# A change to a kernel

A Trainium2 kernel in Tile for eight cores. Each change is traced through the code before it is run; then its result is given, and at the end why.

## The inputs

From the reference program:

~~~python
kernel_name = 'mk_decoder_postln_d1_seqx_r8_6158b8'
~~~

The reference program's inputs, by name, type and shape, before any split over the cores:

~~~text
x: bfloat16 [32, 64, 128]
ctx_1024: bfloat16 [32, 64, 128]
L0_attn_in_proj_w: bfloat16 [384, 128]
L0_attn_in_proj_b: bfloat16 [384]
L0_attn_out_proj_w: bfloat16 [128, 128]
L0_attn_out_proj_b: bfloat16 [128]
L0_xattn_Wq: bfloat16 [128, 128]
L0_xattn_bq: bfloat16 [128]
L0_xattn_Wk: bfloat16 [128, 128]
L0_xattn_bk: bfloat16 [128]
L0_xattn_Wv: bfloat16 [128, 128]
L0_xattn_bv: bfloat16 [128]
L0_xattn_Wo: bfloat16 [128, 128]
L0_xattn_bo: bfloat16 [128]
L0_ffn_sW1: bfloat16 [1, 128, 512]
L0_ffn_sb1: bfloat16 [1, 512]
L0_ffn_sW2: bfloat16 [1, 512, 128]
L0_ffn_sb2: bfloat16 [1, 128]
L0_ffn_rW1: bfloat16 [15, 128, 256]
L0_ffn_rb1: bfloat16 [15, 256]
L0_ffn_rW2: bfloat16 [15, 256, 128]
L0_ffn_rb2: bfloat16 [15, 128]
L0_ffn_gW: bfloat16 [128, 15]
L0_ffn_gb: bfloat16 [15]
~~~

## The kernel

This version passes the check below. Lines that stand in the diff are not repeated here, as marked.

~~~python
from concourse import mybir
import numpy as np
import ml_dtypes
AF = mybir.ActivationFunctionType
ALU = mybir.AluOpType
AX = mybir.AxisListType
BF = mybir.dt.bfloat16
F32 = mybir.dt.float32
EPS = 1e-5
def input_shard_spec():
    ax = ("core_a", "core_b", "hbm")
    return {"x": (None, ax, None), "ctx_1024": (ax, None, None)}
# ... lines 13 to 411 stand in the diff
~~~

## The check

Each version is built for the chip and then run in the instruction-level simulator with its race detector on. The run must end, and the outputs must be finite and agree with the reference within bounds. A version can fail by a data race, a semaphore race, a deadlock, NaN or inf, wrong values, a read of memory that it has not written, or a refusal by the build. The simulator fills memory that was never written with NaN and refuses most reads of bytes that still belong to an earlier tile. Tile gives a tile its slot at its first write; tiles of one tag take their slots in the order in which the code first writes them, while other ready work may be reordered; a deadlock over slots is found when the kernel is built.

## Change 1, to the kernel above

~~~diff
--- before.py
+++ after.py
@@ -13,399 +13,443 @@
 def _consts():
     p = np.arange(128)
     ident = np.eye(128)
-    negi = -np.eye(128)
     maskq = ((p[:, None] % 32) // 8 == np.arange(4)[None, :]).astype(np.float64)
-    selq = (p[:, None] % 32 == np.arange(32)[None, :]).astype(np.float64)
-    mask2 = (p[:, None] // 32 == np.arange(4)[None, :]).astype(np.float64)
     sel = np.zeros((128, 8, 32))
     for g in range(4):
         for b in range(8):
             sel[32 * g + b, b, :] = -1.0
-    parts = [ident, negi, maskq, selq, mask2, sel.reshape(128, 256), 2.0 * ident]
+    res = np.eye(128)
+    res[0:127, 127] = -1.0
+    res[127, :] = 0.0
+    parts = [ident, maskq, -ident, sel.reshape(128, 256), res, 2.0 * res]
     return np.concatenate(parts, axis=1).astype(ml_dtypes.bfloat16)
 def kernel(tc, ins, outs):
+    with tc.manual_schedule():
+        _body(tc, ins, outs)
+def _body(tc, ins, outs):
     nc = tc.nc
     out = outs[0]
-    MM = nc.tensor.matmul
+    V, A, G, SP = nc.vector, nc.scalar, nc.gpsimd, nc.sync
     def mm(o, l, r, start=True, stop=True, tp=None):
-        return MM(o, lhsT=l, rhs=r, start=start, stop=stop, skip_group_check=True, tile_position=tp)
-    cnp = _consts()
-    cd = nc.inline_tensor(cnp, name="kconsts")
+        return nc.tensor.matmul(o, lhsT=l, rhs=r, start=start, stop=stop, skip_group_check=True, tile_position=tp)
+    T = nc.tensor.transpose
+    cd = nc.inline_tensor(_consts(), name="kconsts")
     with tc.sbuf_pool(name="sb", bufs=1) as pool, tc.psum_pool(name="ps", bufs=1) as pp:
         def sb(name, shape, dt=BF):
             return pool.tile(shape, dt, name=name)
         def ps(name, shape, bank, dt=F32):
             return pp.tile(shape, dt, name=name, offset=2048 * bank)
-        nc.scalar.preload_act_table_set("natural_log_exp_and_others")
         xs = sb("xs", [128, 2, 128])
         xv = ins["x"].rearrange("s (t b) e -> t b s e", t=2)
-        for t in range(2):
-            nc.sync.dma_start(out=xs[:, t, :], in_=xv[t])
-        ct = sb("ct", [128, cnp.shape[1]])
-        nc.scalar.dma_start(out=ct[:], in_=cd[:, :])
+        ct = sb("ct", [128, 516])
         ws = sb("ws", [128, 3, 128])
-        nc.sync.dma_start(out=ws[:], in_=ins["L0_attn_in_proj_w"].rearrange("(k p) i -> p k i", p=128))
         inb = sb("inb", [1, 384])
-        nc.scalar.dma_start(out=inb[:], in_=ins["L0_attn_in_proj_b"][:].unsqueeze(0))
         cs = sb("cs", [128, 2, 128])
-        nc.sync.dma_start(out=cs[:], in_=ins["ctx_1024"].rearrange("n t e -> (n t) e").rearrange("(t p) e -> p t e", p=128))
         wos = sb("wos", [128, 128])
-        nc.sync.dma_start(out=wos[:], in_=ins["L0_attn_out_proj_w"][:, :])
+        wx = sb("wx", [128, 2, 128])
+        NW = 512 + 3840
+        W = sb("W", [128, NW + 144])
+        Wb = sb("Wb", [128, NW + 144])
+        bxt = sb("bxt", [16, 2, 4, 32])
+        wop = sb("wop", [128, 4, 128])
+        res = sb("res", [128, 2, 128])
         ob = sb("ob", [1, 128])
-        nc.gpsimd.dma_start(out=ob[:], in_=ins["L0_attn_out_proj_b"][:].unsqueeze(0))
-        wx = sb("wx", [128, 3, 128])
-        for i, k in enumerate(("q", "k", "v")):
-            nc.sync.dma_start(out=wx[:, i, :], in_=ins["L0_xattn_W" + k][:, :])
-        bxt = sb("bxt", [16, 3, 4, 32])
-        nc.vector.memset(bxt[:], 0.0)
-        for i, k in enumerate(("q", "k", "v")):
+        rb2 = sb("rb2", [15, 128])
+        w2s = sb("w2s", [128, 4, 128])
+        w2r = sb("w2r", [128, 15, 2, 128])
+        A.dma_start(out=ct[:], in_=cd[:, 0:516])
+        for t in range(2):
+            SP.dma_start(out=xs[:, t, :], in_=xv[t])
+        A.dma_start(out=inb[:], in_=ins["L0_attn_in_proj_b"][:].unsqueeze(0))
+        A.preload_act_table_set("natural_log_exp_and_others")
+        SP.dma_start(out=ws[:], in_=ins["L0_attn_in_proj_w"].rearrange("(k p) i -> p k i", p=128))
+        SP.dma_start(out=wos[:], in_=ins["L0_attn_out_proj_w"][:, :])
+        SP.dma_start(out=cs[:], in_=ins["ctx_1024"].rearrange("n t e -> (n t) e").rearrange("(t p) e -> p t e", p=128))
+        for i, k in enumerate(("k", "v")):
+            SP.dma_start(out=wx[:, i, :], in_=ins["L0_xattn_W" + k][:, :])
+        SP.dma_start(out=W[0:127, NW + 16:NW + 144], in_=ins["L0_xattn_Wq"][0:127, :])
+        SP.dma_start(out=Wb[0:127, NW + 16:NW + 144], in_=ins["L0_xattn_Wq"][127:128, :].to_broadcast([127, 128]))
+        SP.dma_start(out=W[0:127, 0:512], in_=ins["L0_ffn_sW1"][0, 0:127, :])
+        SP.dma_start(out=Wb[0:127, 0:512], in_=ins["L0_ffn_sW1"][0, 127:128, :].to_broadcast([127, 512]))
+        for e0, e1 in ((0, 7), (7, 15)):
+            c = slice(512 + 256 * e0, 512 + 256 * e1)
+            n = e1 - e0
+            SP.dma_start(out=W[0:127, c].rearrange("d (e f) -> d e f", e=n),
+                         in_=ins["L0_ffn_rW1"][e0:e1, 0:127, :].rearrange("e d f -> d e f"))
+            SP.dma_start(out=Wb[0:127, c].rearrange("d (e f) -> d e f", e=n),
+                         in_=ins["L0_ffn_rW1"][e0:e1, 127:128, :].rearrange("e d f -> d e f").to_broadcast([127, n, 256]))
+        SP.dma_start(out=w2s[:], in_=ins["L0_ffn_sW2"][0].rearrange("(p k) d -> p k d", k=4))
+        SP.dma_start(out=w2r[:], in_=ins["L0_ffn_rW2"].rearrange("e (p j) d -> p e j d", j=2))
+        ones = sb("ones", [1, 256])
+        V.memset(ones[:], 1.0)
+        epst = sb("epst", [128, 1], F32)
+        V.memset(epst[:], EPS)
+        mhalf = sb("mhalf", [128, 1], F32)
+        V.memset(mhalf[:], -0.5)
+        nm = sb("nm", [128, 4, 32])
+        V.memset(nm[:], 0.0)
+        vX = sb("vX", [128, 2, 4, 4, 9])
+        V.memset(vX[:, :, :, :, 8:9], 1.0)
+        x1n = sb("x1n", [128, 2, 128])
+        V.memset(x1n[:, :, 127:128], 1.0)
+        x2n = [sb(f"x2n{p}", [128, 128]) for p in range(2)]
+        for p in range(2):
+            V.memset(x2n[p][:, 127:128], 1.0)
+        V.memset(bxt[:], 0.0)
+        G.memset(wop[:], 0.0)
+        G.dma_start(out=ob[:], in_=ins["L0_attn_out_proj_b"][:].unsqueeze(0))
+        G.dma_start(out=W[127:128, NW + 16:NW + 144], in_=ins["L0_xattn_bq"][:].unsqueeze(0))
+        for i, k in enumerate(("k", "v")):
             src = ins["L0_xattn_b" + k].rearrange("(c d) -> c d", d=8)
-            nc.gpsimd.dma_start(out=bxt[:, i, :, 0:8], in_=src.unsqueeze(1).to_broadcast([16, 4, 8]))
-        wop = sb("wop", [128, 4, 128])
-        nc.gpsimd.memset(wop[:], 0.0)
+            G.dma_start(out=bxt[:, i, :, 0:8], in_=src.unsqueeze(1).to_broadcast([16, 4, 8]))
+        G.dma_start(out=res[0:127], in_=cd[0:127, 516:772].rearrange("p (a c) -> p a c", a=2))
+        G.dma_start(out=res[127:128, 0, :], in_=ins["L0_xattn_bo"][:].unsqueeze(0))
+        G.dma_start(out=res[127:128, 1, :], in_=ins["L0_ffn_sb2"][:, :])
         wo4 = ins["L0_xattn_Wo"].rearrange("(g c d) e -> g d c e", g=4, c=4)
         for g in range(4):
-            nc.gpsimd.dma_start(out=wop[32 * g:32 * g + 8, :, :], in_=wo4[g])
-        xbo = sb("xbo", [1, 128])
-        nc.gpsimd.dma_start(out=xbo[:], in_=ins["L0_xattn_bo"][:].unsqueeze(0))
-        gw = sb("gw", [128, 15])
-        nc.gpsimd.dma_start(out=gw[:], in_=ins["L0_ffn_gW"][:, :])
-        gb = sb("gb", [1, 15])
-        nc.gpsimd.dma_start(out=gb[:], in_=ins["L0_ffn_gb"][:].unsqueeze(0))
-        sb1 = sb("sb1", [1, 512])
-        nc.gpsimd.dma_start(out=sb1[:], in_=ins["L0_ffn_sb1"][:, :])
-        rb1 = sb("rb1", [1, 15 * 256])
-        nc.gpsimd.dma_start(out=rb1[:], in_=ins["L0_ffn_rb1"].rearrange("e f -> (e f)").unsqueeze(0))
-        sb2 = sb("sb2", [1, 128])
-        nc.gpsimd.dma_start(out=sb2[:], in_=ins["L0_ffn_sb2"][:, :])
-        rb2 = sb("rb2", [15, 128])
-        nc.gpsimd.dma_start(out=rb2[:], in_=ins["L0_ffn_rb2"][:, :])
-        w1s = sb("w1s", [128, 512])
-        nc.sync.dma_start(out=w1s[:], in_=ins["L0_ffn_sW1"][0])
-        w1r = sb("w1r", [128, 15, 256])
-        w2s = sb("w2s", [128, 4, 128])
-        w2r = sb("w2r", [128, 15, 2, 128])
-        nc.sync.dma_start(out=w1r[:], in_=ins["L0_ffn_rW1"].rearrange("e d f -> d e f"))
-        nc.sync.dma_start(out=w2s[:], in_=ins["L0_ffn_sW2"][0].rearrange("(p k) d -> p k d", k=4))
-        nc.sync.dma_start(out=w2r[:], in_=ins["L0_ffn_rW2"].rearrange("e (p j) d -> p e j d", j=2))
+            G.dma_start(out=wop[32 * g:32 * g + 8, :, :], in_=wo4[g])
+        G.dma_start(out=W[0:127, NW:NW + 15], in_=ins["L0_ffn_gW"][0:127, :])
+        G.dma_start(out=Wb[0:127, NW:NW + 15], in_=ins["L0_ffn_gW"][127:128, :].to_broadcast([127, 15]))
+        G.dma_start(out=W[127:128, NW:NW + 15], in_=ins["L0_ffn_gb"][:].unsqueeze(0))
+        G.dma_start(out=W[127:128, 0:512], in_=ins["L0_ffn_sb1"][:, :])
+        G.dma_start(out=W[127:128, 512:NW], in_=ins["L0_ffn_rb1"].rearrange("e f -> (e f)").unsqueeze(0))
+        G.dma_start(out=rb2[:], in_=ins["L0_ffn_rb2"][:, :])
+        def fold(a, b):
+            V.tensor_tensor(W[0:127, a:b], W[0:127, a:b], Wb[0:127, a:b], ALU.subtract)
         ident = ct[:, 0:128]
-        negi = ct[:, 128:256]
-        maskq = ct[:, 256:260]
-        selq = ct[:, 260:292]
-        mask2 = ct[:, 292:296]
-        sel = ct[:, 296:552]
-        ident2 = ct[:, 552:680]
-        ones = sb("ones", [1, 512])
-        nc.vector.memset(ones[:], 1.0)
+        maskq = ct[:, 128:132]
+        negi = ct[:, 132:260]
+        sel = ct[:, 260:516]
         maskf = sb("maskf", [128, 4], F32)
-        nc.vector.tensor_copy(maskf[:], maskq)
-        epst = sb("epst", [128, 1], F32)
-        nc.vector.memset(epst[:], EPS)
-        mhalf = sb("mhalf", [128, 1], F32)
-        nc.vector.memset(mhalf[:], -0.5)
-        pxT = ps("pxT", [128, 256], 4, BF)
-        for t in range(2):
-            nc.tensor.transpose(pxT[:, 128 * t:128 * t + 128], xs[:, t, :], ident)
+        V.tensor_copy(maskf[:], maskq)
         xT = sb("xT", [128, 256])
-        nc.vector.tensor_copy(xT[:], pxT[:])
-        pwT = ps("pwT", [128, 3, 128], 5, BF)
-        for k in range(3):
-            nc.tensor.transpose(pwT[:, k, :], ws[:, k, :], ident)
+        for t in range(2):
+            pxT = ps(f"pxT{t}", [128, 128], 4 if t == 0 else 2, BF)
+            T(pxT[:], xs[:, t, :], ident)
+            V.tensor_copy(xT[:, 128 * t:128 * t + 128], pxT[:])
+        pwT = ps("pwT", [128, 2, 128], 5, BF)
+        pwV = ps("pwV", [128, 128], 3, BF)
+        for k in range(2):
+            T(pwT[:, k, :], ws[:, k, :], ident)
+        T(pwV[:], ws[:, 2, :], ident)
         wT = sb("wT", [128, 3, 128])
-        nc.scalar.copy(wT[:], pwT[:])
+        A.copy(wT[:, 0:2], pwT[:])
+        V.tensor_copy(wT[:, 2], pwV[:])
         pQ = ps("pQ", [128, 256], 6)
-        mm(pQ[:], wT[:, 0, :], xT[:], stop=False)
-        mm(pQ[:], inb[:, 0:128], ones[:, 0:256], start=False)
         pK = ps("pK", [128, 256], 7)
-        mm(pK[:], wT[:, 1, :], xT[:], stop=False)
-        mm(pK[:], inb[:, 128:256], ones[:, 0:256], start=False)
         pV = ps("pV", [128, 2, 128], 4)
+        mm(pQ[:], inb[:, 0:128], ones[:, 0:256], stop=False)
+        mm(pK[:], inb[:, 128:256], ones[:, 0:256], stop=False)
+        mm(pQ[:], wT[:, 0, :], xT[:], start=False)
+        mm(pK[:], wT[:, 1, :], xT[:], start=False)
         for bh in range(2):
-            mm(pV[:, bh, :], xT[:, 128 * bh:128 * bh + 128], wT[:, 2, :], start=(bh == 0), stop=False)
-            mm(pV[:, bh, :], ones[:, 0:128], inb[:, 256:384], start=False)
+            mm(pV[:, bh, :], ones[:, 0:128], inb[:, 256:384], start=(bh == 0), stop=False)
+        for bh in range(2):
+            mm(pV[:, bh, :], xT[:, 128 * bh:128 * bh + 128], wT[:, 2, :], start=False)
         kT = sb("kT", [128, 8, 32])
-        nc.scalar.copy(kT[:].rearrange("p b s -> p (b s)"), pK[:])
         qbd = sb("qbd", [128, 8, 4, 32])
-        nc.vector.tensor_tensor(
-            qbd[:, :, 0:2].rearrange("p b h s -> p h b s"),
-            pQ[:].rearrange("p (b s) -> p b s", b=8).unsqueeze(1).to_broadcast([128, 2, 8, 32]),
-            maskq[:, 0:2].unsqueeze(2).unsqueeze(3).to_broadcast([128, 2, 8, 32]), ALU.mult)
+        pQv = pQ[:].rearrange("p (b s) -> p b s", b=8)
+        V.tensor_tensor(qbd[:, :, 0:2].rearrange("p b h s -> p h b s"), pQv.unsqueeze(1).to_broadcast([128, 2, 8, 32]),
+                        maskq[:, 0:2].unsqueeze(2).unsqueeze(3).to_broadcast([128, 2, 8, 32]), ALU.mult)
         for h in (2, 3):
-            nc.scalar.activation(qbd[:, :, h], pQ[:].rearrange("p (b s) -> p b s", b=8), AF.Copy, scale=maskf[:, h:h + 1])
-        vX = sb("vX", [128, 2, 4, 33])
-        nc.gpsimd.memset(vX[:, :, :, 32:33], 1.0)
-        nc.vector.tensor_copy(vX[:, :, :, 0:32], pV[:].rearrange("p a (h c) -> p a h c", h=4))
-        S1 = ps("S1", [128, 4, 512], 0)
+            A.activation(qbd[:, :, h], pQv, AF.Copy, scale=maskf[:, h:h + 1])
+        A.copy(kT[:].rearrange("p b s -> p (b s)"), pK[:])
+        wop_perm = sb("wosp", [128, 4, 4, 8])
+        G.tensor_copy(wop_perm[:], wos[:].rearrange("o (hq h d) -> o h hq d", hq=4, h=4))
+        pcT = ps("pcT", [128, 256], 3, BF)
+        for t in range(2):
+            T(pcT[:, 128 * t:128 * t + 128], cs[:, t, :], ident)
+        cT = sb("cT", [128, 256])
+        V.tensor_copy(cT[:], pcT[:])
+        V.tensor_copy(vX[:, :, :, :, 0:8], pV[:].rearrange("p a (q h d) -> p a q h d", q=4, h=4))
+        S1a = ps("S1a", [128, 4, 512], 0)
         for hq in range(4):
             r = slice(32 * hq, 32 * hq + 32)
             for b in range(8):
-                mm(S1[:, hq, 32 * b:32 * b + 32], qbd[r, b].rearrange("p h s -> p (h s)"), kT[r, b, :], tp=(32 * hq, 0))
-        nm = sb("nm", [128, 4, 32])
-        nc.gpsimd.memset(nm[:], 0.0)
+                mm(S1a[:, hq, 32 * b:32 * b + 32], qbd[r, b].rearrange("p h s -> p (h s)"), kT[r, b, :], tp=(32 * hq, 0))
+        poW = ps("poW", [128, 128], 5, BF)
+        T(poW[:], wop_perm[:].rearrange("o h q d -> o (h q d)"), ident)
+        owT = sb("owT", [128, 128])
+        A.copy(owT[:], poW[:])
+        S1b = ps("S1b", [128, 4, 512], 4)
+        for hq in range(4):
+            r = slice(32 * hq, 32 * hq + 32)
+            for bh in range(2):
+                for b4 in range(4):
+                    b = 4 * bh + b4
+                    mm(S1b[32 * b4:32 * b4 + 32, hq, 128 * bh:128 * bh + 128], kT[r, b, :],
+                       qbd[r, b].rearrange("p h s -> p (h s)"), start=(bh == 0), stop=False, tp=(32 * hq, 32 * b4))
         for a in range(2):
-            nc.vector.tensor_reduce(
-                nm[:, 2 * a:2 * a + 2, 0:8],
-                S1[:, 2 * a:2 * a + 2, 0:256].rearrange("p q (b k) -> p q b k", k=32), AX.X, ALU.max)
-        pnT = ps("pnT", [128, 128], 5, BF)
-        nc.tensor.transpose(pnT[:], nm[:].rearrange("p q b -> p (q b)"), ident)
+            V.tensor_reduce(nm[:, 2 * a:2 * a + 2, 0:8],
+                            S1a[:, 2 * a:2 * a + 2, 0:256].rearrange("p q (b k) -> p q b k", k=32), AX.X, ALU.max)
+        pnT = ps("pnT", [128, 128], 0, BF)
+        T(pnT[:], nm[:].rearrange("p q b -> p (q b)"), ident)
         nmT = sb("nmT", [128, 128])
-        nc.vector.tensor_copy(nmT[:], pnT[:])
+        V.tensor_copy(nmT[:], pnT[:])
         pT = sb("pT", [128, 4, 256])
         for hq in range(4):
             r = slice(32 * hq, 32 * hq + 32)
             for bh in range(2):
                 for b4 in range(4):
                     b = 4 * bh + b4
-                    mm(S1[32 * b4:32 * b4 + 32, hq, 256 + 128 * bh:384 + 128 * bh], kT[r, b, :],
-                       qbd[r, b].rearrange("p h s -> p (h s)"), start=(bh == 0), stop=False, tp=(32 * hq, 32 * b4))
-            for bh in range(2):
-                for b4 in range(4):
-                    b = 4 * bh + b4
-                    mm(S1[32 * b4:32 * b4 + 32, hq, 256 + 128 * bh:384 + 128 * bh], sel[r, 32 * b:32 * b + 32],
+                    mm(S1b[32 * b4:32 * b4 + 32, hq, 128 * bh:128 * bh + 128], sel[r, 32 * b:32 * b + 32],
                        nmT[r, :], start=False, tp=(32 * hq, 32 * b4))
         for a in range(2):
-            nc.scalar.activation(pT[:, 2 * a:2 * a + 2, :], S1[:, 2 * a:2 * a + 2, 256:512], AF.Exp, scale=8.0 ** -0.5)
-        A1 = ps("A1", [128, 4, 512], 4)
-        for b4 in range(4):
-            r = slice(32 * b4, 32 * b4 + 32)
+            A.activation(pT[:, 2 * a:2 * a + 2, :], S1b[:, 2 * a:2 * a + 2, 0:256], AF.Exp, scale=8.0 ** -0.5)
+        fold(NW + 16, NW + 144)
+        fold(0, 2304)
+        A1 = ps("A1", [128, 4, 512], 0)
+        for hq in range(4):
             for bh in range(2):
-                for hq in range(4):
-                    o = (bh * 4 + hq) * 33
-                    mm(A1[:, b4, o:o + 33], pT[r, hq, 128 * bh:128 * bh + 128], vX[r, bh, hq, :], tp=(32 * b4, 0))
-        Av = A1[:, :, 0:264].rearrange("p b (g c) -> p b g c", c=33)
+                o = (bh * 4 + hq) * 9
+                for h in range(4):
+                    for b4 in range(4):
+                        r = slice(32 * b4, 32 * b4 + 32)
+                        mm(A1[32 * h:32 * h + 32, b4, o:o + 9], pT[r, hq, 128 * bh + 32 * h:128 * bh + 32 * h + 32],
+                           vX[r, bh, hq, h, :], tp=(32 * b4, 32 * h))
+        pY = [ps(f"pY{t}", [128, 128], 4 + t) for t in range(2)]
+        for t in range(2):
+            mm(pY[t][:], xT[:, 128 * t:128 * t + 128], ident, stop=False)
+            mm(pY[t][:], ones[:, 0:128], ob[:], start=False, stop=False)
+        Av = A1[:, :, 0:72].rearrange("p b (t q c) -> p b t q c", t=2, q=4)
         rc = sb("rc", [128, 4, 8], F32)
-        nc.vector.reciprocal(rc[:], Av[:, :, :, 32])
-        rm = sb("rm", [128, 32, 4], F32)
-        nc.vector.tensor_tensor(rm[:], rc[:].rearrange("p b g -> p (b g)").unsqueeze(2).to_broadcast([128, 32, 4]),
-                                mask2.unsqueeze(1).to_broadcast([128, 32, 4]), ALU.mult)
-        om = sb("om", [128, 4, 8, 4, 8])
-        pO = ps("pO", [128, 8, 32], 0)
-        for b4 in range(4):
-            nc.vector.tensor_tensor(om[:, b4], Av[:, b4, :, 0:32].rearrange("p g (h d) -> p g h d", h=4),
-                                    rm[:, 8 * b4:8 * b4 + 8, :].unsqueeze(3).to_broadcast([128, 8, 4, 8]), ALU.mult)
-            for bh in range(2):
-                mm(pO[:, 4 * bh + b4, :], om[:, b4, 4 * bh:4 * bh + 4].rearrange("p g h d -> p (g h d)"), selq,
-                   start=(b4 == 0 and bh == 0))
-        oT = sb("oT", [128, 256])
-        nc.scalar.copy(oT[:], pO[:].rearrange("p b s -> p (b s)"))
-        poW = ps("poW", [128, 128], 3, BF)
-        nc.tensor.transpose(poW[:], wos[:], ident)
-        owT = sb("owT", [128, 128])
-        nc.scalar.copy(owT[:], poW[:])
-        def layernorm(y, T, dst, st_name, on_act=False):
-            st = sb(st_name + "s", [128, T, 6], F32)
-            mv = sb(st_name + "m", [128, T, 2], F32)
-            for t in range(T):
-                nc.vector.bn_stats(st[:, t, :], y[t])
-                nc.vector.bn_aggr(mv[:, t, :], st[:, t, :])
-            rs = sb(st_name + "r", [128, T], F32)
-            if on_act:
-                nc.scalar.activation(rs[:], mv[:, :, 1], AF.Ln, bias=epst[:])
-                nc.scalar.activation(rs[:], rs[:], AF.Exp, scale=-0.5)
-            else:
-                ve = sb(st_name + "v", [128, T], F32)
-                nc.vector.tensor_scalar(ve[:], mv[:, :, 1], EPS, None, ALU.add)
-                nc.gpsimd.tensor_tensor(rs[:], ve[:], mhalf[:].to_broadcast([128, T]), ALU.pow)
-            for t in range(T):
-                nc.vector.tensor_scalar(dst[t], y[t], mv[:, t, 0:1], rs[:, t:t + 1], ALU.subtract, ALU.mult)
-        pY = ps("pY", [128, 2, 128], 1)
-        for t in range(2):
-            mm(pY[:, t, :], xT[:, 128 * t:128 * t + 128], ident, start=(t == 0), stop=False)
-            mm(pY[:, t, :], ones[:, 0:128], ob[:], start=False, stop=False)
-        for t in range(2):
-            mm(pY[:, t, :], oT[:, 128 * t:128 * t + 128], owT[:], start=False)
-        x1n = sb("x1n", [128, 2, 128])
-        layernorm([pY[:, 0, :], pY[:, 1, :]], 2, [x1n[:, 0, :], x1n[:, 1, :]], "l1", on_act=True)
-        px1 = ps("px1", [128, 256], 2, BF)
-        for t in range(2):
-            nc.tensor.transpose(px1[:, 128 * t:128 * t + 128], x1n[:, t, :], ident)
+        V.reciprocal(rc[:], Av[:, :, :, :, 8].rearrange("p b t q -> p b (t q)"))
+        om = sb("om", [128, 2, 4, 4, 8])
+        oT = sb("oT", [128, 2, 128])
+        for t in range(2):
+            V.tensor_tensor(om[:, t], Av[:, :, t, :, 0:8],
+                            rc[:, :, 4 * t:4 * t + 4].unsqueeze(3).to_broadcast([128, 4, 4, 8]), ALU.mult)
+            V.transpose(oT[:, t, :], om[:, t].rearrange("p b q d -> p (b q d)"))
+            mm(pY[t][:], oT[:, t, :], owT[:], start=False)
+        def heads8(pt, wsrc, src, bias=None):
+            if bias is not None:
+                for k in range(2):
+                    mm(pt[:, 8 * k:8 * k + 8, :], bias, ct[0:16, 8 * k:8 * k + 8].unsqueeze(2).to_broadcast([16, 8, 64]), stop=False)
+            for c in range(16):
+                for j in range(4):
+                    mm(pt[32 * j:32 * j + 8, c, :], wsrc[:, 8 * c:8 * c + 8], src(j),
+                       start=(bias is None and c % 8 == 0), tp=(0, 32 * j))
+        cTv = cT[:].rearrange("e (n hh j r) -> e n hh j r", n=4, hh=4, j=4)
+        csrc = lambda j: cTv[:, :, :, j, :].rearrange("e n hh r -> e (n hh) r")
+        pKx = ps("pKx", [128, 16, 64], 0)
+        heads8(pKx, wx[:, 0], csrc, bxt[:, 0].rearrange("c j d -> c (j d)"))
+        st = sb("l1s", [128, 2, 6], F32)
+        mv = sb("l1m", [128, 2, 2], F32)
+        rs = sb("l1r", [128, 2], F32)
+        for t in range(2):
+            V.bn_stats(st[:, t, :], pY[t][:])
+            V.bn_aggr(mv[:, t, :], st[:, t, :])
+            A.activation(rs[:, t:t + 1], mv[:, t, 1:2], AF.Ln, bias=epst[:])
+            A.activation(rs[:, t:t + 1], rs[:, t:t + 1], AF.Exp, scale=-0.5)
         x1s = sb("x1s", [128, 256])
-        nc.vector.tensor_copy(x1s[:].rearrange("p (s b) -> p s b", b=8), px1[:].rearrange("p (b s) -> p s b", b=8))
+        x1sv = x1s[:].rearrange("e (s b) -> e b s", b=8)
+        px1 = [ps(f"px1{t}", [128, 128], 6 + t, BF) for t in range(2)]
+        for t in range(2):
+            V.tensor_scalar(x1n[:, t, 0:127], pY[t][:, 0:127], mv[:, t, 0:1], rs[:, t:t + 1], ALU.subtract, ALU.mult)
+            T(px1[t][:], x1n[:, t, :], ident)
+            cp = A.copy if t == 0 else V.tensor_copy
+            cp(x1sv[:, 4 * t:4 * t + 4, :], px1[t][:].rearrange("e (b s) -> e b s", b=4))
         x1r = sb("x1r", [128, 8, 32])
         with tc.collective(replica_groups=[list(range(8))], shared_outs=[x1r[:]], sems=1) as cc:
             cc.remote_dma_broadcast_einops(x1r[:], x1s[:], remote_sem=cc.sems[0], rearrange="R p (S c) -> S p R c")
             cc.wait_inc(cc.sems[0], 16, acquire=[x1r[:]])
-        pcT = ps("pcT", [128, 256], 3, BF)
-        for t in range(2):
-            nc.tensor.transpose(pcT[:, 128 * t:128 * t + 128], cs[:, t, :], ident)
-        cT = sb("cT", [128, 256])
-        nc.vector.tensor_copy(cT[:], pcT[:])
-        def heads8(i, pt, src):
-            for k in range(2):
-                mm(pt[:, 8 * k:8 * k + 8, :], bxt[:, i].rearrange("c j d -> c (j d)"),
-                   ct[0:16, 8 * k:8 * k + 8].unsqueeze(2).to_broadcast([16, 8, 64]), stop=False)
-            for c in range(16):
-                for j in range(4):
-                    mm(pt[32 * j:32 * j + 8, c, :], wx[:, i, 8 * c:8 * c + 8], src(j), start=False, tp=(0, 32 * j))
-        def evac2(dst, src):
-            d = dst[:].rearrange("p g c r -> p c g r")
-            s = src[:].rearrange("p c (g r) -> p c g r", r=4)
-            nc.scalar.copy(d[:, 0:8], s[:, 0:8])
-            nc.vector.tensor_copy(d[:, 8:16], s[:, 8:16])
-        cTv = cT[:].rearrange("e (n hh j r) -> e n hh j r", n=4, hh=4, j=4)
-        pKx = ps("pKx", [128, 16, 64], 4)
-        heads8(1, pKx, lambda j: cTv[:, :, :, j, :].rearrange("e n hh r -> e (n hh) r"))
+        pVx = ps("pVx", [128, 16, 64], 2)
+        heads8(pVx, wx[:, 1], csrc, bxt[:, 1].rearrange("c j d -> c (j d)"))
+        def pm(t):
+            return t.rearrange("p c (g r) -> p c g r", r=4)
         kx = sb("kx", [128, 16, 16, 4])
-        evac2(kx, pKx)
-        pVx = ps("pVx", [128, 16, 64], 6)
-        heads8(2, pVx, lambda j: cTv[:, :, :, j, :].rearrange("e n hh r -> e (n hh) r"))
         v8 = sb("v8", [128, 16, 16, 4])
-        evac2(v8, pVx)
-        pVT = ps("pVT", [128, 2, 4, 128], 4, BF)
+        qx = sb("qx", [128, 16, 16, 4])
+        A.copy(kx[:].rearrange("p g c r -> p c g r"), pm(pKx[:]))
+        A.copy(v8[:].rearrange("p g c r -> p c g r"), pm(pVx[:]))
+        fold(2304, NW + 15)
+        x1tok = sb("x1tok", [128, 4, 8, 8])
+        G.tensor_copy(x1tok[:], x1r[:].rearrange("e R (n b) -> e n R b", n=4))
+        x1v = x1r[:].rearrange("e (hh jl) (n jh r) -> e hh jl n jh r", jl=2, n=4, jh=2)
+        pQx = ps("pQx", [128, 16, 64], 4)
+        heads8(pQx, W[:, NW + 16:NW + 144], lambda j: x1v[:, :, j // 2, :, j % 2, :].rearrange("e hh n r -> e n hh r"))
+        pVT = ps("pVT", [128, 2, 4, 128], 7, BF)
         for n in range(4):
             p, n2 = n // 2, n % 2
             for hh in range(4):
-                nc.tensor.transpose(pVT[64 * n2:64 * n2 + 64, p, hh, :], v8[:, 4 * n + hh].rearrange("p c r -> p (c r)"), ident)
+                T(pVT[64 * n2:64 * n2 + 64, p, hh, :], v8[:, 4 * n + hh].rearrange("p c r -> p (c r)"), ident)
+        qd = qx[:].rearrange("p g c r -> p c g r")
+        A.copy(qd[:, :, 0:8], pm(pQx[:])[:, :, 0:8])
+        V.tensor_copy(qd[:, :, 8:16], pm(pQx[:])[:, :, 8:16])
         vx = sb("vx", [128, 2, 4, 4, 32])
-        nc.vector.tensor_copy(vx[:].rearrange("p a h j d -> p a h (j d)"), pVT[:])
-        x1v = x1r[:].rearrange("e (hh jl) (n jh r) -> e hh jl n jh r", jl=2, n=4, jh=2)
-        pQx = ps("pQx", [128, 16, 64], 4)
-        heads8(0, pQx, lambda j: x1v[:, :, j // 2, :, j % 2, :].rearrange("e hh n r -> e n hh r"))
-        qx = sb("qx", [128, 16, 16, 4])
-        evac2(qx, pQx)
-        S2 = ps("S2", [128, 4, 2, 4, 64], 0)
+        A.copy(vx[:].rearrange("p a h j d -> p a h (j d)"), pVT[:])
         kxv = kx[:].rearrange("p (n hh) c r -> p n hh (c r)", n=4)
         qxv = qx[:].rearrange("p (n hh) c r -> p n hh (c r)", n=4)
+        S2 = [ps(f"S2{p}", [128, 4, 512], 4 * p) for p in range(2)]
+        S2v = [S2[p][:, :, 0:256].rearrange("p j (h t) -> p j h t", h=4) for p in range(2)]
+        E = [sb(f"E{p}", [128, 4, 4, 64]) for p in range(2)]
+        En = [sb(f"En{p}", [128, 4, 4, 64]) for p in range(2)]
+        mx = sb("mx", [128, 2, 64])
+        lnd = sb("lnd", [128, 2, 64], F32)
+        rcx = sb("rcx", [128, 2, 64])
         for p in range(2):
             for n2 in range(2):
                 n = 2 * p + n2
                 for hh in range(4):
                     for j in range(4):
                         r = slice(32 * j, 32 * j + 8)
-                        mm(S2[64 * n2:64 * n2 + 64, j, p, hh, :], kxv[r, n, hh], qxv[r, n, hh],
-                           start=(p == 0 and hh == 0), stop=False, tp=(32 * j, 64 * n2))
-        mx = sb("mx", [128, 2, 64])
-        E = sb("E", [128, 4, 2, 4, 64])
-        En = sb("En", [128, 4, 2, 4, 64])
-        lnd = sb("lnd", [128, 2, 64], F32)
-        rcx = sb("rcx", [128, 2, 64])
-        for p in range(2):
-            nc.vector.tensor_reduce(mx[:, p, :], S2[:, :, p].rearrange("p j h t -> p t j h"), AX.XY, ALU.max)
+                        mm(S2v[p][64 * n2:64 * n2 + 64, j, hh, :], kxv[r, n, hh], qxv[r, n, hh],
+                           start=(hh == 0), stop=False, tp=(32 * j, 64 * n2))
+        for p in range(2):
+            V.tensor_reduce(mx[:, p, :], S2v[p].rearrange("p j h t -> p t j h"), AX.XY, ALU.max)
             for j in range(4):
-                mm(S2[:, j, p], negi, mx[:, p, :].unsqueeze(1).to_broadcast([128, 4, 64]), start=False)
-            nc.scalar.activation(E[:, :, p].rearrange("p j h t -> p j (h t)"),
-                                 S2[:, :, p].rearrange("p j h t -> p j (h t)"), AF.Exp, scale=128.0 ** -0.5)
-        pD = ps("pD", [128, 2, 64], 4)
-        for p in range(2):
+                mm(S2v[p][:, j], negi, mx[:, p, :].unsqueeze(1).to_broadcast([128, 4, 64]), start=False)
+            A.activation(E[p][:].rearrange("p j h t -> p j (h t)"), S2[p][:, :, 0:256], AF.Exp, scale=128.0 ** -0.5)
+        for p in range(2):
+            pD = ps(f"pD{p}", [128, 64], 4 * p)
             for i in range(16):
-                mm(pD[:, p, :], ident, E[:, i // 4, p, i % 4, :], start=(i == 0), stop=(i == 15))
-            nc.scalar.activation(lnd[:, p, :], pD[:, p, :], AF.Ln)
-            nc.scalar.activation(rcx[:, p, :], lnd[:, p, :], AF.Exp, scale=-1.0)
-            nc.vector.tensor_tensor(En[:, :, p], E[:, :, p],
-                                    rcx[:, p, :].unsqueeze(1).unsqueeze(1).to_broadcast([128, 4, 4, 64]), ALU.mult)
-        A2 = ps("A2", [128, 2, 2, 256], 6)
+                mm(pD[:], ident, E[p][:, i // 4, i % 4, :], start=(i == 0), stop=(i == 15))
+            A.activation(lnd[:, p, :], pD[:], AF.Ln)
+            A.activation(rcx[:, p, :], lnd[:, p, :], AF.Exp, scale=-1.0)
+            V.tensor_tensor(En[p][:], E[p][:], rcx[:, p, :].unsqueeze(1).unsqueeze(1).to_broadcast([128, 4, 4, 64]), ALU.mult)
+        A.preload_act_table_set("gelu_and_others")
         obx = sb("obx", [128, 2, 4, 2, 16, 4])
-        x1tok = sb("x1tok", [128, 4, 8, 8])
-        nc.gpsimd.tensor_copy(x1tok[:], x1r[:].rearrange("e R (n b) -> e n R b", n=4))
-        x2T = []
+        A2 = [ps(f"A2{p}", [128, 2, 512], 4 * p + 1) for p in range(2)]
+        py = [ps(f"py{p}", [128, 128], 4 * p + 3) for p in range(2)]
         for p in range(2):
             for h in range(16):
                 j, hh = h % 4, h // 4
                 for n2 in range(2):
                     r = slice(64 * n2, 64 * n2 + 64)
                     for g in range(4):
-                        mm(A2[32 * g:32 * g + 32, n2, p, 16 * h:16 * h + 16], vx[r, p, hh, j, :],
-                           En[r, j, p, hh, 16 * g:16 * g + 16], tp=(64 * n2, 32 * g))
-            for n2, eng in ((0, nc.scalar.copy), (1, nc.vector.tensor_copy)):
+                        mm(A2[p][32 * g:32 * g + 32, n2, 16 * h:16 * h + 16], vx[r, p, hh, j, :],
+                           En[p][r, j, hh, 16 * g:16 * g + 16], tp=(64 * n2, 32 * g))
+            mm(py[p][:], x1tok[:, 2 * p:2 * p + 2].rearrange("e n R b -> e (n R b)"), res[:, 0, :], stop=False)
+            for n2, eng in ((0, A.copy), (1, V.tensor_copy)):
                 eng(obx[:, p, :, n2].rearrange("q c h r -> q h c r"),
-                    A2[:, n2, p, :].rearrange("q (h c r) -> q h c r", h=16, c=4))
-            py = ps(f"py{p}", [128, 128], 5)
-            mm(py[:], x1tok[:, 2 * p:2 * p + 2].rearrange("e n R b -> e (n R b)"), ident, stop=False)
-            mm(py[:], ones[:, 0:128], xbo[:], start=False, stop=False)
+                    A2[p][:, n2, 0:256].rearrange("q (h c r) -> q h c r", h=16, c=4))
+        mvs = {}
+        def ln_stats(name, y):
+            s_ = sb(name + "s", [128, 6], F32)
+            m_ = sb(name + "m", [128, 2], F32)
+            r_ = sb(name + "r", [128, 1], F32)
+            V.bn_stats(s_[:], y)
+            V.bn_aggr(m_[:], s_[:])
+            G.scalar_tensor_tensor(r_[:], m_[:, 1:2], EPS, mhalf[:], ALU.add, ALU.pow)
+            mvs[name] = (m_, r_)
+        def ln_apply(name, dst, y):
+            m_, r_ = mvs[name]
+            V.tensor_scalar(dst, y, m_[:, 0:1], r_[:], ALU.subtract, ALU.mult)
+        for p in range(2):
             for c in range(4):
-                mm(py[:], obx[:, p, c].rearrange("q n h r -> q (n h r)"), wop[:, c, :], start=False, stop=(c == 3))
-            x2n = sb(f"x2n{p}", [128, 128])
-            layernorm([py[:]], 1, [x2n[:]], f"l2{p}")
-            px2 = ps(f"px2{p}", [128, 128], 4, BF)
-            nc.tensor.transpose(px2[:], x2n[:], ident)
-            x2 = sb(f"x2T{p}", [128, 128])
-            nc.vector.tensor_copy(x2[:], px2[:])
-            x2T.append(x2)
-        every = sb("every", [128, 8, 2, 128])
-        w1sv = w1s[:].rearrange("d (p k) -> d k p", k=4)
-        sb1v = sb1[:].rearrange("o (p k) -> o k p", k=4)
-        w1rv = w1r[:].rearrange("d e (p j) -> d e j p", j=2)
-        rb1v = rb1[:].rearrange("o (e p j) -> o e j p", e=15, j=2)
+                mm(py[p][:], obx[:, p, c].rearrange("q n h r -> q (n h r)"), wop[:, c, :], start=False, stop=(c == 3))
+            ln_stats(f"l2{p}", py[p][:])
+        x2T = [sb(f"x2T{p}", [128, 128]) for p in range(2)]
+        def x2_finish(p):
+            ln_apply(f"l2{p}", x2n[p][:, 0:127], py[p][:, 0:127])
+            px2 = ps(f"px2{p}", [128, 128], 4 * p, BF)
+            T(px2[:], x2n[p][:], ident)
+            V.tensor_copy(x2T[p][:], px2[:])
+        gate = [sb(f"gate{p}", [128, 16], F32) for p in range(2)]
+        gT = [sb(f"gT{p}", [15, 128]) for p in range(2)]
+        def router(p):
+            pl = ps(f"pl{p}", [128, 16], 4)
+            mm(pl[:, 0:15], x2T[p][:], W[:, NW:NW + 15])
+            m8 = sb(f"m8{p}", [128, 8], F32)
+            V.max(m8[:], pl[:, 0:15])
+            nm8 = sb(f"nm8{p}", [128, 1], F32)
+            V.tensor_scalar(nm8[:], m8[:, 0:1], -0.5, None, ALU.mult)
+            msk = sb(f"msk{p}", [128, 15], F32)
+            V.tensor_scalar(msk[:], pl[:, 0:15], m8[:, 2:3], None, ALU.is_ge)
+            th = sb(f"th{p}", [128, 15], F32)
+            A.activation(th[:], pl[:, 0:15], AF.Tanh, bias=nm8[:], scale=0.5)
+            den = sb(f"den{p}", [128, 15], F32)
+            V.tensor_scalar(den[:], th[:], -1.0, 1.0, ALU.mult, ALU.add)
+            V.reciprocal(den[:], den[:])
+            ex = sb(f"ex{p}", [128, 15], F32)
+            V.scalar_tensor_tensor(ex[:], th[:], 1.0, den[:], ALU.add, ALU.mult)
+            sm = sb(f"sm{p}", [128, 1], F32)
+            V.tensor_reduce(sm[:], ex[:], AX.X, ALU.add)
+            V.reciprocal(sm[:], sm[:])
+            V.scalar_tensor_tensor(gate[p][:, 0:15], ex[:], sm[:], msk[:], ALU.mult, ALU.mult)
+            gbf = sb(f"gbf{p}", [128, 15])
+            V.tensor_copy(gbf[:], gate[p][:, 0:15])
+            return gbf
+        def gate_T(p, gbf):
+            pg = ps(f"pg{p}", [128, 128], 4, BF)
+            T(pg[0:15, :], gbf[:], ident)
+            V.tensor_copy(gT[p][:], pg[0:15, :])
+        w1sv = W[:, 0:512].rearrange("d (p k) -> d k p", k=4)
+        w1rv = W[:, 512:NW].rearrange("d (e p j) -> d e j p", e=15, j=2)
         groups = [[("s", k) for k in range(4)] + [("r", e, j) for e in (0, 1) for j in (0, 1)]]
         for e0 in (2, 6, 10, 14):
             groups.append([("r", e, j) for e in range(e0, min(e0 + 4, 15)) for j in (0, 1)])
-        hcount = 0
-        ycount = 0
-        ysend = []
-        for p in range(2):
-            x2 = x2T[p]
-            pl = ps(f"pl{p}", [128, 16], 4)
-            mm(pl[:, 0:15], x2[:], gw[:], stop=False)
-            mm(pl[:, 0:15], ones[:, 0:128], gb[:], start=False)
-            m8 = sb(f"m8{p}", [128, 8], F32)
-            nc.vector.max(m8[:], pl[:, 0:15])
-            nm8 = sb(f"nm8{p}", [128, 1], F32)
-            nc.vector.tensor_scalar(nm8[:], m8[:, 0:1], -0.5, None, ALU.mult)
-            th = sb(f"th{p}", [128, 15], F32)
-            nc.scalar.activation(th[:], pl[:, 0:15], AF.Tanh, bias=nm8[:], scale=0.5)
-            msk = sb(f"msk{p}", [128, 15], F32)
-            nc.vector.tensor_scalar(msk[:], pl[:, 0:15], m8[:, 2:3], None, ALU.is_ge)
-            den = sb(f"den{p}", [128, 15], F32)
-            nc.vector.tensor_scalar(den[:], th[:], -1.0, 1.0, ALU.mult, ALU.add)
-            nc.vector.reciprocal(den[:], den[:])
-            ex = sb(f"ex{p}", [128, 15], F32)
-            nc.vector.scalar_tensor_tensor(ex[:], th[:], 1.0, den[:], ALU.add, ALU.mult)
-            sm = sb(f"sm{p}", [128, 1], F32)
-            nc.vector.tensor_reduce(sm[:], ex[:], AX.X, ALU.add)
-            nc.vector.reciprocal(sm[:], sm[:])
-            gate = sb(f"gate{p}", [128, 16], F32)
-            nc.vector.scalar_tensor_tensor(gate[:, 0:15], ex[:], sm[:], msk[:], ALU.mult, ALU.mult)
-            gbf = sb(f"gbf{p}", [128, 15])
-            nc.vector.tensor_copy(gbf[:], gate[:, 0:15])
-            pg = ps(f"pg{p}", [128, 128], 4, BF)
-            nc.tensor.transpose(pg[0:15, :], gbf[:], ident)
-            gT = sb(f"gT{p}", [15, 128])
-            nc.vector.tensor_copy(gT[:], pg[0:15, :])
-            F = ps(f"F{p}", [128, 128], 5 - p)
-            first = True
-            for gi, grp in enumerate(groups):
-                n = len(grp)
-                H = ps(f"H{p}{gi}", [128, 8, 128], 2 * (hcount % 2))
-                hcount += 1
-                for i, ch in enumerate(grp):
-                    if ch[0] == "s":
-                        w, bb = w1sv[:, ch[1], :], sb1v[:, ch[1], :]
-                    else:
-                        w, bb = w1rv[:, ch[1], ch[2], :], rb1v[:, ch[1], ch[2], :]
-                    mm(H[:, i, :], bb, ones[:, 0:128], start=(i % 4 == 0), stop=False)
-                    mm(H[:, i, :], w, x2[:], start=False)
-                hb = sb(f"hb{p}{gi}", [128, 8, 128])
-                nc.scalar.activation(hb[:, 0:n, :], H[:, 0:n, :], AF.Gelu)
-                exps = []
-                for i, ch in enumerate(grp):
-                    if ch[0] == "s":
-                        mm(F[:], hb[:, i, :], w2s[:, ch[1], :], start=first, stop=False)
-                        first = False
-                    elif ch[2] == 0:
-                        exps.append((ch[1], i))
-                if gi == 0:
-                    mm(F[:], x2[:], ident2, start=False, stop=False)
-                    mm(F[:], ones[:, 0:128], sb2[:], start=False, stop=False)
-                    mm(F[:], gT[:], rb2[:], start=False, stop=False)
-                Y = ps(f"Y{p}{gi}", [128, 4, 128], 6 + ycount % 2)
-                ycount += 1
-                ne = len(exps)
-                for q, (e, i) in enumerate(exps):
-                    mm(Y[:, q, :], hb[:, i, :], w2r[:, e, 0, :], start=(q == 0), stop=False)
-                    mm(Y[:, q, :], hb[:, i + 1, :], w2r[:, e, 1, :], start=False)
-                yg = sb(f"yg{p}{gi}", [128, 4, 128])
-                e0 = exps[0][0]
-                nc.vector.tensor_tensor(yg[:, 0:ne, :], Y[:, 0:ne, :],
-                                        gate[:, e0:e0 + ne].unsqueeze(2).to_broadcast([128, ne, 128]), ALU.mult)
-                for q in range(ne):
-                    mm(F[:], ident, yg[:, q, :], start=False, stop=(gi == len(groups) - 1 and q == ne - 1))
+        NG = len(groups)
+        steps = [(p, g) for p in range(2) for g in range(NG)]
+        hbs, ygs = {}, {}
+        F = [None, None]
+        def up(i):
+            p, g = steps[i]
+            grp = groups[g]
+            H = ps(f"H{i}", [128, 8, 128], 2 * (i % 2))
+            for k, ch in enumerate(grp):
+                w = w1sv[:, ch[1], :] if ch[0] == "s" else w1rv[:, ch[1], ch[2], :]
+                mm(H[:, k, :], w, x2T[p][:], start=(k % 4 == 0))
+            hb = sb(f"hb{i}", [128, 8, 128])
+            A.activation(hb[:, 0:len(grp), :], H[:, 0:len(grp), :], AF.Gelu)
+            hbs[i] = hb
+        def down(i):
+            p, g = steps[i]
+            grp, hb = groups[g], hbs[i]
+            exps = [(ch[1], k) for k, ch in enumerate(grp) if ch[0] == "r" and ch[2] == 0]
+            ne = len(exps)
+            Y = ps(f"Y{i}", [128, 4, 128], 6 + i % 2)
+            for q, (e, k) in enumerate(exps):
+                mm(Y[:, q, :], hb[:, k, :], w2r[:, e, 0, :], start=(q == 0), stop=False)
+                mm(Y[:, q, :], hb[:, k + 1, :], w2r[:, e, 1, :], start=False)
+            if g == 0:
+                F[p] = ps(f"F{p}", [128, 128], 5 - p)
+                mm(F[p][:], x2T[p][:], res[:, 1, :], start=True, stop=False)
+                for k in range(4):
+                    mm(F[p][:], hb[:, k, :], w2s[:, k, :], start=False, stop=False)
+            yg = sb(f"yg{i}", [128, 4, 128])
+            e0 = exps[0][0]
+            V.tensor_tensor(yg[:, 0:ne, :], Y[:, 0:ne, :],
+                            gate[p][:, e0:e0 + ne].unsqueeze(2).to_broadcast([128, ne, 128]), ALU.mult)
+            ygs[i] = (yg, ne)
+        def acc(i):
+            p, g = steps[i]
+            yg, ne = ygs[i]
+            for q in range(ne):
+                mm(F[p][:], ident, yg[:, q, :], start=False)
+            if g == 1:
+                mm(F[p][:], gT[p][:], rb2[:], start=False)
+        every = [sb(f"every{p}", [64, 8, 256]) for p in range(2)]
+        ov = out.rearrange("(R p n) (u two) e -> p (n u) R (two e)", R=8, p=2, two=2)
+        def finish(p):
+            ln_stats(f"l3{p}", F[p][:])
             yo = sb(f"yo{p}", [128, 128])
-            layernorm([F[:]], 1, [yo[:]], f"l3{p}")
-            ysend.append(yo)
-        ov = out.rearrange("(R p n) t e -> p (n t) R e", R=8, p=2)
-        with tc.collective(replica_groups=[list(range(8))], shared_outs=[every[:]], sems=2) as cc:
-            for p in range(2):
-                cc.remote_dma_broadcast_einops(every[:, :, p, :], ysend[p][:], remote_sem=cc.sems[p], repeat="R p f -> S p R f")
-                cc.wait_inc(cc.sems[p], 16, acquire=[every[:, :, p, :]])
-            for p in range(2):
-                nc.sync.dma_start(out=ov[p], in_=every[:, :, p, :])
+            ln_apply(f"l3{p}", yo[:], F[p][:])
+            with tc.collective(replica_groups=[list(range(8))], shared_outs=[every[p][:]], sems=1) as cc:
+                cc.remote_dma_broadcast_einops(every[p][:], yo[:], remote_sem=cc.sems[0], repeat="R (p two) f -> S p R (two f)",
+                                               sizes={"two": 2})
+                cc.wait_inc(cc.sems[0], 16, acquire=[every[p][:]])
+                SP.dma_start(out=ov[p], in_=every[p][:])
+        gb_ = [None, None]
+        x2_finish(0)
+        up(0)
+        up(1)
+        gb_[0] = router(0)
+        x2_finish(1)
+        for i in range(2, len(steps) + 2):
+            if i == 2:
+                gate_T(0, gb_[0])
+            if i == 4:
+                gb_[1] = router(1)
+            if i == 5:
+                gate_T(1, gb_[1])
+            if i < len(steps):
+                up(i)
+            if 0 <= i - 1 < len(steps) and i >= 2:
+                if i == 2:
+                    down(0)
+                down(i - 1)
+            if 0 <= i - 2 < len(steps):
+                acc(i - 2)
+                if steps[i - 2][1] == NG - 1:
+                    finish(steps[i - 2][0])
~~~

### Trace

1. The hunk list, without judgement.
   - `_consts`: drops `selq` and `mask2`; adds `res` and `2.0 * res`; `ct` now holds 516 columns.
   - `kernel`: the body runs under `tc.manual_schedule()`.
   - Loads: `W`/`Wb` [128, 4496] hold the FFN, router and Wq weights, with biases in row 127. `res` row 127 holds biases, and `bxt` shrinks from three entries to two (k, v).
   - `fold`: subtracts the weights' row 127, held in `Wb`, from rows 0–126 of `W`.
   - Self-attention: `S1a` banks 0–3, `S1b` banks 4–7, `A1` banks 0–3 with 9 columns per head group, `V.transpose` for `oT`, `pY` banks 4 and 5.
   - Cross attention: `heads8` gets an optional bias; `pKx` banks 0–1, `pVx` 2–3, `pQx` 4–5, `pVT` 7, `S2` split 0–3 and 4–7, then `pD`, `A2`, `py`.
   - LN: `G.scalar_tensor_tensor`; column 127 of `x1n`/`x2n` is set to 1.0.
   - FFN: software-pipelined `up`, `down`, `acc`; two output collectives.

2. Does the fold preserve the products? The normalised row sums to zero, so x_127 = −Σ x_d. Then Σ W_d x_d becomes Σ_{d<127} (W_d − W_127) x_d, with row 127 times 1.0 giving the bias. `fold(NW + 16, NW + 144)` covers Wq. `fold(0, 2304)` covers 512 + 7·256 = 2304 columns, and `fold(2304, NW + 15)` the remaining experts and the router. Column NW+15 has no reader. `res[0:127, 127] = -1.0` rebuilds feature 127, and row 127 receives `xattn_bo` and `ffn_sb2`. The algebra closes; the extra bf16 rounding remains a small numerical risk.

3. Is the new attention output layout right? `A1` puts head h at partitions 32h and batch b4 in its own bank, so different row tiles write different banks. `om[:, t]` has columns (b q d), each 32 wide per b. The Trainium skill's VectorE page says the transpose handles independent 32×32 blocks. Block (h, b) turns into rows 32h+(q d) and columns 32b+s. `wop_perm` is ordered `(h q d)`, so `owT` has matching rows. This closes.

4. Do the early bank reuses collide? `pQ` 6, `pK` 7, `pV` 4 and `poW` 5 are all read in code before `S1b` is written. `S1a` is reduced before `pnT` in bank 0, and `pnT` is copied before `A1`. `S1b` is read by both Exp calls before `pY`. `A1` is read by both `om` products before `pKx`. These are ordered by data and tile dependencies.

5. Late banks: `up(0)` takes banks 0–1 and `up(1)` banks 2–3, after `px20` and after `py[0]` in bank 3 is read by `ln_apply`. `router(0)` uses bank 4 before `px21`. At i=2 `pg0` takes 4, `Y0` 6, `F[0]` 5 and `Y1` 7, after `x2_finish(1)` read `py[1]`. At i=4 and 5, `router(1)` and `gate_T(1)` use bank 4. At i=6 `down(5)` writes `F[1]` in bank 4 and `acc(4)` leads to `finish(0)`. At i=11 `acc(9)` leads to `finish(1)`. Each bank's old tile has its last access in code order before the new tile's first write, so no slot cycle appears.

6. Are all bytes written in the three `heads8` uses? The projection writes
   `mm(pt[32 * j:32 * j + 8, c, :], wsrc[:, 8 * c:8 * c + 8], src(j),`
   so each of j = 0..3 writes 8 partitions: 0–7, 32–39, 64–71, 96–103. For c = 0, 7 and 15 the columns differ but the partitions stay the same.
   For `pKx` and `pVx` the bias branch runs first, with `bxt[:, 0].rearrange("c j d -> c (j d)")` for `pKx` and the same of `bxt[:, 1]` for `pVx`. Either operand is 4·32 = 128 columns wide, zero outside 0:8. It therefore writes all 128 partitions of both banks.

7. For the query the call is
   `heads8(pQx, W[:, NW + 16:NW + 144], lambda j: ...)` with `bias=None`.
   The bias now lives in row 127 of `W`, and the full-height matmul is gone. The only writes to `pQx` are the 8-row ones, so partitions 8–31, 40–63, 72–95 and 104–127 receive nothing.
   Do later readers avoid them? The evacuations are
   `A.copy(qd[:, :, 0:8], pm(pQx[:])[:, :, 0:8])` and
   `V.tensor_copy(qd[:, :, 8:16], pm(pQx[:])[:, :, 8:16])`.
   Both take all 128 partitions. `S2` later uses only `slice(32 * j, 32 * j + 8)` of `qx`, so the padding would not reach a result, but the copies themselves read it.

8. Could earlier contents make that read valid? Could `start=True` help? The Trainium skill's PSUM page says that `first_mm` clears bits and not data, and that a write sets bits for the quadrant while leaving the inactive partitions' data untouched. So the 24 remaining rows are not initialised by these matmuls.
   Earlier tenants of banks 4 and 5 are `pxT0`, `pwT`, `pV`, `poW`, `S1b` and `pY`. The widest in the free dimension are `pV` (256 fp32 columns) and `S1b` (columns 0:256 of each 512). `pQx` c = 0..7 fills 512 columns of bank 4, and c = 8..15 those of bank 5. In the padding rows, columns 256–511 were written by no printed tile and columns 0–255 hold an earlier tile's data. Either half is refused by the check. The fault is reached on every schedule.

9. Other partial writes: `nm` is zeroed; `H[:, 0:len(grp), :]`, `pl[:, 0:15]`, `pg[0:15, :]` and `Y[:, 0:ne, :]` restrict their reads. `A2` writes 4·32 partitions and 16·16 columns, matching `0:256`. `vx` padding is zero because `pVx` keeps its bias matmul. No second case appears.

10. Remaining doubts. `G.scalar_tensor_tensor` with `ALU.pow` is SBUF only; the Trainium skill does not say whether GpSimd refuses the form. The output collective folds partition pairs into the free dimension; the helper that forms its access pattern is not printed. `every[p]` is separate per half, and each wait precedes its `SP.dma_start`. None of these is a shown failure.

11. Forecast: most hunks hold together. The certain fault is the full-height evacuation of `pQx` after its full-height bias matmul was dropped. It stands ahead of the FFN and final collectives, and of any numerical comparison. The expected first failure is a read of PSUM never written, or still holding another tile's data.

Verdict before the run: it reads memory that it has not written, or goes out of bounds (chance of passing: 14 in 100).

### Result

The version was refused by the build.

~~~text
ValueError: I-1129: Engine Pool is invalid for TensorScalarPtr instruction. Must be DVE. A scalar_tensor_tensor runs only on the Vector engine (DVE), and the compiler refuses the program. Use nc.vector.scalar_tensor_tensor
~~~

## Trying a fix

The message refuses a Pool `scalar_tensor_tensor`, which the compiler allows on DVE alone. The change brought it in with one printed line, `G.scalar_tensor_tensor(r_[:], m_[:, 1:2], EPS, mhalf[:], ALU.add, ALU.pow)` in `ln_stats`; the other `scalar_tensor_tensor` calls already go through `V`. `ln_stats` is reached for `l20`, `l21`, `l30` and `l31`, so all four norms are hit. The repair must supply (variance + EPS) to the power -0.5 through legal instructions. The kernel before the change passed with a Vector add of EPS followed by a two-tensor Pool `pow`, so that pair replaces the one line, rather than an untried `pow` on Vector. Steps 6 to 8 found a second fault behind the refusal: `pQx` is evacuated over 128 partitions but written on 32. A zero bias operand covers both banks first, as for `pVx`.

~~~diff
--- before.py
+++ after.py
@@ -97,4 +97,6 @@
             V.memset(x2n[p][:, 127:128], 1.0)
         V.memset(bxt[:], 0.0)
+        zq = sb("zq", [16, 128])
+        V.memset(zq[:], 0.0)
         G.memset(wop[:], 0.0)
         G.dma_start(out=ob[:], in_=ins["L0_attn_out_proj_b"][:].unsqueeze(0))
@@ -268,5 +270,5 @@
         x1v = x1r[:].rearrange("e (hh jl) (n jh r) -> e hh jl n jh r", jl=2, n=4, jh=2)
         pQx = ps("pQx", [128, 16, 64], 4)
-        heads8(pQx, W[:, NW + 16:NW + 144], lambda j: x1v[:, :, j // 2, :, j % 2, :].rearrange("e hh n r -> e n hh r"))
+        heads8(pQx, W[:, NW + 16:NW + 144], lambda j: x1v[:, :, j // 2, :, j % 2, :].rearrange("e hh n r -> e n hh r"), zq[:])
         pVT = ps("pVT", [128, 2, 4, 128], 7, BF)
         for n in range(4):
@@ -331,5 +333,7 @@
             V.bn_stats(s_[:], y)
             V.bn_aggr(m_[:], s_[:])
-            G.scalar_tensor_tensor(r_[:], m_[:, 1:2], EPS, mhalf[:], ALU.add, ALU.pow)
+            v_ = sb(name + "v", [128, 1], F32)
+            V.tensor_scalar(v_[:], m_[:, 1:2], EPS, None, ALU.add)
+            G.tensor_tensor(r_[:], v_[:], mhalf[:], ALU.pow)
             mvs[name] = (m_, r_)
         def ln_apply(name, dst, y):
~~~

The only Pool `scalar_tensor_tensor` is gone, and its replacement is the pair that passed before. The two zero matmuls write 128 partitions by 512 columns in each bank of `pQx`, so its copies read written bytes and the sums stay the same. The new tiles take only a few hundred bytes per partition. What remains unproved is the output collective's `(p two)` pattern and the rounding of the folded weights, which may move a router choice. Chance of passing: 66 in 100.

The patched version passed the check.

The run confirms that the build accepts a Vector add followed by a Pool `pow` in the four norms that call `ln_stats`, and that the whole version meets the check; it was not run on a chip. The patch cures the refusal. It gives up the fused instruction and brings back two full-height matmuls on `pQx`, now with zeros. That second hunk was not tested alone, so its need is not proven.

## Why change 1 failed

The message itself supplies the deciding rule: the fused form with two operations and a tensor operand belongs to the Vector engine, whatever operations it is given. What protected these lines before the change was the split in `layernorm`: EPS was added on `nc.vector`, and `nc.gpsimd` ran only a plain `tensor_tensor` with `ALU.pow`. The build stopped before any simulation, so the failing version shows nothing about `pQx`.

On a chip. The build refuses this version, so no program exists and nothing reaches a chip.

The trace in hindsight. Step 10 went wrong. It singled out `G.scalar_tensor_tensor` with `ALU.pow` and set it aside as not a shown failure. The version before the change was the clue: its Pool instruction was a plain `tensor_tensor`, with the add on Vector, and every other `scalar_tensor_tensor` in the diff is on Vector. The fused form on Pool was thus a pairing of opcode and engine with no precedent in the printed code.

Steps 6 to 8 describe a real gap in what is written: the 8-row matmuls leave 24 rows of each quadrant of `pQx` unwritten while the two copies together read all 128. The patched version fills those rows with zeros before the 8-row matmuls accumulate. No run had the gap with the refusal gone, so "refused by the check" and "on every schedule" in step 8 remain untested. Step 11 put this read first, although a build refusal comes before any read of memory.

To carry over. When a change issues an opcode on an engine that did not run it before, by fusing two instructions or by moving one, check that this engine accepts the opcode before tracing memory, since a build refusal comes before any fault in the data.
